# A change to a kernel

A Trainium2 kernel in raw Bass. Each change is traced through the code before it is run; then its result is given, and at the end why.

## The inputs

From the reference program:

~~~python
kernel_name = 'mk_adaln_ffn_d1_seqx_r8_4db4c5'
_drawn_inputs = setup_inputs
def setup_inputs(seed: int=0):
    np.random.seed(seed)
    _w = jnp.asarray
    def _rec_inputs():
        import jax
        import jax.numpy as jnp
        _rk = jax.random.key(seed)
        x = -7.109e-05 + 0.9999 * jax.random.normal(jax.random.fold_in(_rk, 1), (64, 32, 512), jnp.float32)
        _lenS = 32 - jax.random.randint(jax.random.fold_in(_rk, 7), (64,), 0, max(1, 32 // 4) + 1, jnp.int32)
        _lenS2 = 32 - jax.random.randint(jax.random.fold_in(_rk, 8), (64,), 0, max(1, 32 // 4) + 1, jnp.int32)
        itok_B_0_15 = jax.random.randint(jax.random.fold_in(_rk, 11), (64,), 0, 16, jnp.int32)
        return (x, itok_B_0_15)
    x, itok_B_0_15 = _rec_inputs()
    def _L0_cond_setup():
        import jax, jax.numpy as jnp
        import numpy as np
        B, C, T = (64, 32, 512)
        S, D = (16, 32)
        key = jax.random.key(seed)
        k1, k2, k3 = jax.random.split(key, 3)
        x = jax.random.normal(k1, (B, C, T), dtype=jnp.float32)
        condition = jax.random.randint(k2, (B,), 0, S, dtype=jnp.int64)
        bound = float(np.sqrt(6.0 / C))
        weights = jax.random.uniform(k3, (S, C, D), dtype=jnp.float32, minval=-bound, maxval=bound)
        return {'x': x, 'condition': condition, 'weights': weights}
    _L0_cond_all = _L0_cond_setup()
    _L0_cond_in = {k: v for k, v in _L0_cond_all.items() if k in ('weights',)}
    del _L0_cond_all
    def _L0_ffn_setup():
        import jax, jax.numpy as jnp
        import numpy as np
        BATCH, TOK, DIM, OUT = (4, 256, 512, 512)
        E, R, TOP_K = (8, 16, 2)
        SCALING = 16.0 / R
        key = jax.random.key(seed)
        ks = jax.random.split(key, 6)
        return {'x': jax.random.normal(ks[0], (BATCH, TOK, DIM), dtype=jnp.float32), 'W_base': jax.random.normal(ks[1], (OUT, DIM), dtype=jnp.float32) / np.sqrt(DIM), 'b_base': jax.random.normal(ks[2], (OUT,), dtype=jnp.float32) * 0.01, 'W_gate': jax.random.normal(ks[3], (E, DIM), dtype=jnp.float32) * 0.01, 'A': jax.random.normal(ks[4], (E, R, DIM), dtype=jnp.float32) / np.sqrt(DIM), 'B': jax.random.normal(ks[5], (OUT, OUT // OUT * R * 0 + R), dtype=jnp.float32)[None].repeat(E, 0) * 0.0 + jax.random.normal(ks[5], (E, OUT, R), dtype=jnp.float32) * 0.02}
    _L0_ffn_all = _L0_ffn_setup()
    _L0_ffn_in = {k: v for k, v in _L0_ffn_all.items() if k in ('W_base', 'b_base', 'W_gate', 'A', 'B')}
    del _L0_ffn_all
    return {'x': x, 'itok_B_0_15': itok_B_0_15, 'L0_cond_weights': _L0_cond_in['weights'], 'L0_ffn_W_base': _L0_ffn_in['W_base'], 'L0_ffn_b_base': _L0_ffn_in['b_base'], 'L0_ffn_W_gate': _L0_ffn_in['W_gate'], 'L0_ffn_A': _L0_ffn_in['A'], 'L0_ffn_B': _L0_ffn_in['B']}
def setup_inputs(seed=0):
    import zlib
    import numpy as np
    out = dict(_drawn_inputs(seed))
    spreads = {}
    factors = {'L0_ffn_b_base': 8.0}
    for name, (base, spread) in spreads.items():
        noise = np.random.default_rng([zlib.crc32(name.encode()), seed]).standard_normal(out[name].shape)
        drawn = base * np.exp(spread * noise) if base else spread * noise
        out[name] = jnp.asarray(drawn.astype(out[name].dtype))
    for name, factor in factors.items():
        out[name] = (out[name] * factor).astype(out[name].dtype)
    return out
~~~

## The kernel

This version passes the check below.

~~~python
import concourse.bass as bass
from concourse import mybir
from contextlib import ExitStack
def adaln_ffn_kernel(
    nc: bass.Bass,
    x: bass.AP,
    cond: bass.AP,
    cond_w: bass.AP,
    w_all: bass.AP,
    b_lora: bass.AP,
    bias: bass.AP,
    out: bass.AP,
):
    f32 = mybir.dt.float32
    f32r = mybir.dt.float32r
    bf16 = mybir.dt.bfloat16
    i32 = mybir.dt.int32
    u32 = mybir.dt.uint32
    ALU = mybir.AluOpType
    ACT = mybir.ActivationFunctionType
    AXIS = mybir.AxisListType
    P = 128
    BATCHES, C, D = x.shape
    Q = P // C
    TILES = BATCHES // Q
    CHUNKS = D // P
    RANKS = b_lora.shape[0]
    E = w_all.shape[1] - D - RANKS
    R = RANKS // E
    OUT = D
    ROWS = cond_w.shape[0]
    K = ROWS // P
    BASE, H, G = OUT // 2, RANKS // 2, E // 2
    HALF = BASE + H
    ALL = 2 * HALF + E
    SIDE = H + BASE + H + E
    LAST = TILES - 1
    ORDER = [(c, n) for c in range(CHUNKS) for n in range(3)]
    FIRST_ORDER = [(0, 0), (0, 1), (0, 2), (1, 0), (1, 2), (2, 0), (1, 1), (2, 2), (2, 1), (3, 0), (3, 2), (3, 1)]
    SHARED_CHUNK = 1
    STEPS = len(ORDER)
    TURN_AT, LORA_AT = 4, 9
    SECOND_MIX_AT = 4
    TAIL = LAST - 1, LAST
    STEPS_BETWEEN = 8
    TAIL_TURN_AT = 6, 9, 6
    PICKED = 2
    PICK_READY = {(0, 0): 1, (0, K // 2): 2, (1, 0): 3}
    WARM_BEFORE, WARM_BEHIND, WARM_BETWEEN, WARM_AFTER = (512, 512, 512, 256), (512, 512), (128,), ((512,), (128,))
    x_tiles = x.rearrange("(t q) c n -> t (q c) n", q=Q)
    out_tiles = out.rearrange("(t q) c n -> t (q c) n", q=Q)
    batch_cond = cond.rearrange("(q c) t -> c q t", c=C)[0, :, :]
    w_chunks = w_all.rearrange("(c p) n -> c p n", p=P)
    ctx = ExitStack()
    with ctx:
        def sb(name, shape, dt=f32):
            return ctx.enter_context(nc.sbuf_tensor(name, shape, dt))
        def ps(name):
            return ctx.enter_context(nc.psum_tensor(name, [P, 512], f32))
        def sem(name):
            return ctx.enter_context(nc.semaphore(name))
        x_sb = sb("x_sb", [P, TILES, D])
        w_raw = sb("w_raw", [P, CHUNKS, ALL])
        w_hi = sb("w_hi", [P, CHUNKS, ALL], f32r)
        w_lo = sb("w_lo", [P, CHUNKS, ALL], f32r)
        b_raw = sb("b_raw", [P, OUT])
        b_hi = sb("b_hi", [P, OUT], f32r)
        b_lo = sb("b_lo", [P, OUT], f32r)
        bias_sb = sb("bias_sb", [P, OUT])
        ones = nc.const_aps.tensor(1.0, [P, 512], bf16)
        ident = sb("ident", [P, P])
        diag_mask = sb("diag_mask", [P, Q, C])
        channel = sb("channel", [P, 1], i32)
        expert_ids = sb("expert_ids", [P, E])
        first_cond = sb("first_cond", [Q, TILES], i32)
        own_row = sb("own_row", [Q, Q])
        own_cond = sb("own_cond", [Q, PICKED, Q], bf16)
        PARTS = 3
        table = sb("table", [P, PARTS, K, C])
        table_parts = table.ap().bitcast(bf16).rearrange("p s k (d h) -> p s k d h", h=2)[:, :, :, :, 1]
        row_less_channel = sb("row_less_channel", [P, K, C])
        pick = sb("pick", [P, PICKED, K, Q, C], bf16)
        cond_sb = sb("cond_sb", [P, TILES], i32)
        row_ids = sb("row_ids", [P, TILES], i32)
        mixw = sb("mixw", [P, TILES, C])
        mix = [sb(f"mix{i}", [P, Q, C]) for i in range(2)]
        y_hi = [sb(f"y_hi{i}", [P, D], f32r) for i in range(2)]
        y_lo = [sb(f"y_lo{i}", [P, D], f32r) for i in range(2)]
        hw = [sb(f"hw{i}", [P, RANKS]) for i in range(2)]
        hwT_hi = [sb(f"hwT_hi{i}", [P, P], f32r) for i in range(2)]
        hwT_lo = [sb(f"hwT_lo{i}", [P, P], f32r) for i in range(2)]
        top = sb("top", [P, 8])
        top_ids = sb("top_ids", [P, 8], u32)
        one_hot = sb("one_hot", [P, 2, E])
        second = sb("second", [P, 1])
        total = sb("total", [P, 1])
        weight = sb("weight", [P, 1])
        route = sb("route", [P, E])
        y_ps = [ps(f"y_ps{i}") for i in range(2)]
        main_ps = [ctx.enter_context(nc.psum_tensor(f"main_ps{i}", [P, 2, 512], f32)) for i in range(2)]
        hwT_ps = [ps(f"hwT_ps{i}") for i in range(2)]
        cond_ps = main_ps[1][:, 1, 0:PICKED * Q].rearrange("p (t q) -> p t q", t=PICKED)
        picked_ps = [main_ps[t][:, 0, 0:PARTS * C].rearrange("p (s d) -> p s d", s=PARTS) for t in range(PICKED)]
        x_landed = [sem(f"x_landed{t}") for t in range(TILES)]
        mixw_landed = [sem(f"mixw_landed{t}") for t in range(PICKED, TILES)]
        first_cond_landed = sem("first_cond_landed")
        cond_landed = sem("cond_landed")
        table_landed = sem("table_landed")
        w_landed = [sem(f"w_landed{c}") for c in range(CHUNKS)]
        b_landed = sem("b_landed")
        bias_landed = sem("bias_landed")
        own_row_ready = sem("own_row_ready")
        row_less_channel_ready = sem("row_less_channel_ready")
        table_part_ready = sem("table_part_ready")
        channel_ready = sem("channel_ready")
        cleared = sem("cleared")
        mask_cleared = sem("mask_cleared")
        mask_ready = sem("mask_ready")
        experts_ready = sem("experts_ready")
        ident_ready = sem("ident_ready")
        own_cond_ready = sem("own_cond_ready")
        cond_spread = sem("cond_spread")
        pick_ready = sem("pick_ready")
        picked = sem("picked")
        first_mixw_ready = sem("first_mixw_ready")
        rows_ready = sem("rows_ready")
        mix_ready = sem("mix_ready")
        xb_ready = sem("xb_ready")
        w_hi_ready = sem("w_hi_ready")
        w_rest_ready = sem("w_rest_ready")
        w_lo_ready = sem("w_lo_ready")
        b_hi_ready = sem("b_hi_ready")
        b_lo_ready = sem("b_lo_ready")
        first_y_done = sem("first_y_done")
        first_y_hi_ready = sem("first_y_hi_ready")
        first_y_lo_ready = sem("first_y_lo_ready")
        y_done = sem("y_done")
        y_hi_ready = sem("y_hi_ready")
        y_lo_ready = sem("y_lo_ready")
        main_done = sem("main_done")
        top_ready = sem("top_ready")
        ids_ready = sem("ids_ready")
        one_hot_ready = sem("one_hot_ready")
        second_ready = sem("second_ready")
        total_ready = sem("total_ready")
        weight_ready = sem("weight_ready")
        hw_ready = sem("hw_ready")
        hwT_done = sem("hwT_done")
        hwT_hi_ready = sem("hwT_hi_ready")
        hwT_lo_ready = sem("hwT_lo_ready")
        base_done = sem("base_done")
        result_ready = sem("result_ready")
        stored = sem("stored")
        def side_sums(t):
            return main_ps[t % 2][:, 1, 0:SIDE]
        def base_sums(t):
            return [main_ps[t % 2][:, 0, 0:BASE], main_ps[t % 2][:, 1, H:H + BASE]]
        def two_runs(of, step, count):
            first = of[:, 0:count]
            return bass.AP(first.tensor, first.offset, [first.ap[0], [step, 2], [1, count]])
        def first_halves():
            for h, bank in enumerate((y_ps[0], hwT_ps[0])):
                f = slice(h * D // 2, (h + 1) * D // 2)
                yield bank[:, 0:D // 2], y_hi[0][:, f], y_lo[0][:, f]
        block = ctx.enter_context(nc.Block())
        @block.sync
        def _(sp):
            def load_x(t):
                sp.dma_start(x_sb[:, t, :], x_tiles[t, :, :]).then_inc(x_landed[t], 16)
            def load_w(c):
                sp.dma_start(w_raw[:, c, :], w_chunks[c, :, :]).then_inc(w_landed[c], 16)
            sp.dma_start(first_cond[:, :], batch_cond).then_inc(first_cond_landed, 16)
            load_x(0)
            load_w(0)
            load_x(1)
            load_w(1)
            load_w(2)
            load_w(3)
            sp.dma_start(b_raw[:, :], b_lora).then_inc(b_landed, 16)
            load_x(2)
            sp.wait_ge(mixw_landed[0], 16)
            sp.dma_start(bias_sb[:, :], bias.to_broadcast([P, OUT])).then_inc(bias_landed, 16)
            load_x(3)
            for t in range(LAST):
                if t + 4 < TILES:
                    sp.wait_ge(y_done, t + 2)
                    load_x(t + 4)
                sp.wait_ge(result_ready, t + 1)
                sp.dma_start(out_tiles[t, :, :], x_sb[:, t, :]).then_inc(stored, 16)
            sp.wait_ge(result_ready, TILES + 1)
            sp.dma_start(out_tiles[LAST, :, 0:BASE], x_sb[:, LAST, 0:BASE]).then_inc(stored, 16)
            sp.wait_ge(stored, 16 * (TILES + 1))
        @block.gpsimd
        def _(pool):
            pool.memset(own_row[:, :], 0.0).then_inc(cleared, 1)
            pool.wait_ge(cleared, 1)
            pool.affine_select(out=own_row[:, :], in_=own_row[:, :], compare_op=ALU.not_equal,
                               fill=float(C), base=0, pattern=[[-1, Q]], channel_multiplier=1)\
                .then_inc(own_row_ready, 1)
            pool.iota(row_less_channel[:, :, :], [[1, K], [-1, C]], base=0, channel_multiplier=K,
                      allow_small_or_imprecise_dtypes=True).then_inc(row_less_channel_ready, 1)
            pool.wait_ge(own_row_ready, 1)
            pool.wait_ge(row_less_channel_ready, 1)
            for q in range(Q):
                last = pool.iota(channel[q * C:(q + 1) * C, :], [[0, 1]], base=0, channel_multiplier=1)
            last.then_inc(channel_ready, 1)
            pool.wait_ge(channel_ready, 1)
            pool.wait_ge(table_part_ready, 1)
            pool.tensor_tensor(table[:, 2, :, :], table[:, 1, :, :], table_parts[:, 1, :, :],
                               ALU.subtract).then_inc(table_part_ready, 1)
            def gather(t):
                pool.indirect_dma_start(mixw[:, t, :], None, cond_w,
                                        bass.IndirectOffsetOnAxis(row_ids[:, t:t + 1], 0))\
                    .then_inc(mixw_landed[t - PICKED], 16)
            pool.wait_ge(rows_ready, 1)
            gather(2)
            gather(3)
            pool.memset(ident[:, :], 0.0).then_inc(cleared, 1)
            pool.wait_ge(cleared, 2)
            pool.affine_select(out=ident[:, :], in_=ident[:, :], compare_op=ALU.not_equal, fill=1.0,
                               base=0, pattern=[[-1, P]], channel_multiplier=1).then_inc(ident_ready, 1)
            pool.iota(expert_ids[:, :], [[1, E]], base=0, channel_multiplier=0,
                      allow_small_or_imprecise_dtypes=True).then_inc(experts_ready, 1)
            for t in range(4, TILES):
                pool.wait_ge(y_done, t - 2)
                gather(t)
        @block.scalar
        def _(act):
            def split_w(c):
                act.wait_ge(w_landed[c], 16)
                n = slice(0, HALF if c == SHARED_CHUNK else ALL)
                act.activation(w_hi[:, c, n], w_raw[:, c, n], ACT.Copy).then_inc(w_hi_ready, 1)
            def split_y(t):
                act.wait_ge(y_done, t + 1)
                if t >= 2:
                    act.wait_ge(main_done, t - 1)
                act.activation(y_hi[t % 2][:, :], y_ps[t % 2][:, :], ACT.Copy).then_inc(y_hi_ready, 1)
            def exp_second(t):
                act.wait_ge(top_ready, t + 1)
                act.activation(second[:, :], top[:, 0:1], ACT.Exp, bias=top[:, 1:2], scale=-1.0)\
                    .then_inc(second_ready, 1)
            def split_hwT(t):
                act.wait_ge(hwT_done, t + 1)
                if t >= 2:
                    act.wait_ge(base_done, t - 1)
                act.activation(hwT_hi[t % 2][:, :], hwT_ps[t % 2][:, 0:P], ACT.Copy)\
                    .then_inc(hwT_hi_ready, 1)
            act.dma_start(table[:, 0, :, :], cond_w.rearrange("(p k) d -> p k d", k=K)).then_inc(table_landed, 16)
            act.dma_start(cond_sb[:, :], cond).then_inc(cond_landed, 16)
            split_w(0)
            for (y, hi, _), done, ready in zip(first_halves(), (first_y_done, y_done),
                                               (first_y_hi_ready, y_hi_ready)):
                act.wait_ge(done, 1)
                act.activation(hi, y, ACT.Copy).then_inc(ready, 1)
            split_w(1)
            split_w(2)
            split_w(3)
            split_y(1)
            act.wait_ge(b_landed, 16)
            act.activation(b_hi[:, :], b_raw[:, :], ACT.Copy).then_inc(b_hi_ready, 1)
            for t in range(1, TILES):
                exp_second(t - 1)
                if t < LAST:
                    split_y(t + 1)
                split_hwT(t - 1)
            exp_second(LAST)
            split_hwT(LAST)
            act.wait_ge(result_ready, TILES)
            act.dma_start(out_tiles[LAST, :, BASE:OUT], x_sb[:, LAST, BASE:OUT]).then_inc(stored, 16)
        @block.vector
        def _(dve):
            dve.memset(diag_mask[:, :, :], 0.0).then_inc(mask_cleared, 1)
            dve.wait_ge(mask_cleared, 1)
            for q in range(Q):
                last = dve.memset(diag_mask[q * C:(q + 1) * C, q, :], 1.0)
            last.then_inc(mask_ready, 1)
            dve.wait_ge(first_cond_landed, 16)
            dve.wait_ge(own_row_ready, 1)
            dve.tensor_tensor(own_cond[:, :, :], own_row[:, :].unsqueeze(1).to_broadcast([Q, PICKED, Q]),
                              first_cond[:, 0:PICKED].unsqueeze(2).to_broadcast([Q, PICKED, Q]),
                              ALU.mult).then_inc(own_cond_ready, 1)
            dve.wait_ge(table_landed, 16)
            dve.tensor_tensor(table[:, 1, :, :], table[:, 0, :, :], table_parts[:, 0, :, :],
                              ALU.subtract).then_inc(table_part_ready, 1)
            dve.wait_ge(row_less_channel_ready, 1)
            dve.wait_ge(cond_spread, 1)
            def compare(t, rows):
                shape = [P, rows.stop - rows.start, Q, C]
                dve.tensor_tensor(pick[:, t, rows, :, :],
                                  cond_ps[:, t, :].unsqueeze(1).unsqueeze(3).to_broadcast(shape),
                                  row_less_channel[:, rows, :].unsqueeze(2).to_broadcast(shape),
                                  ALU.is_equal).then_inc(pick_ready, 1)
            compare(0, slice(0, K // 2))
            compare(0, slice(K // 2, K))
            compare(1, slice(0, K))
            def select(t):
                if t < PICKED:
                    dve.wait_ge(picked, t + 1)
                    dve.tensor_reduce(mixw[:, t, :], picked_ps[t].rearrange("p s d -> p d s"), AXIS.X, ALU.add)\
                        .then_inc(first_mixw_ready, 1)
                    dve.wait_ge(first_mixw_ready, t + 1)
                    dve.wait_ge(mask_ready, 1)
                else:
                    dve.wait_ge(mixw_landed[t - PICKED], 16)
                if t >= 2:
                    dve.wait_ge(y_done, t - 1)
                dve.tensor_tensor(mix[t % 2][:, :, :],
                                  mixw[:, t, :].unsqueeze(1).to_broadcast([P, Q, C]),
                                  diag_mask[:, :, :], ALU.mult).then_inc(mix_ready, 1)
            def low_w(c):
                dve.wait_ge(w_hi_ready, c + 1)
                dve.tensor_tensor(w_lo[:, c, :], w_raw[:, c, :], w_hi[:, c, :].bitcast(f32),
                                  ALU.subtract).then_inc(w_lo_ready, 1)
            def high_w_rest():
                dve.wait_ge(w_landed[SHARED_CHUNK], 16)
                dve.tensor_copy(w_hi[:, SHARED_CHUNK, HALF:ALL], w_raw[:, SHARED_CHUNK, HALF:ALL])\
                    .then_inc(w_rest_ready, 1)
                dve.wait_ge(w_rest_ready, 1)
            def low_b():
                dve.wait_ge(b_hi_ready, 1)
                dve.tensor_tensor(b_lo[:, :], b_raw[:, :], b_hi[:, :].bitcast(f32), ALU.subtract)\
                    .then_inc(b_lo_ready, 1)
            def low_y(t):
                dve.wait_ge(y_hi_ready, t + 1)
                dve.tensor_tensor(y_lo[t % 2][:, :], y_ps[t % 2][:, :], y_hi[t % 2][:, :].bitcast(f32),
                                  ALU.subtract).then_inc(y_lo_ready, 1)
            def route_tile(t, h, logits):
                dve.wait_ge(main_done, t + 1)
                if t >= 1:
                    dve.wait_ge(second_ready, t)
                dve.max(top[:, :], logits).then_inc(top_ready, 1)
                dve.wait_ge(top_ready, t + 1)
                dve.max_index(top_ids[:, :], top[:, :], logits).then_inc(ids_ready, 1)
                dve.wait_ge(ids_ready, t + 1)
                dve.tensor_tensor(one_hot[:, :, :],
                                  expert_ids[:, :].unsqueeze(1).to_broadcast([P, 2, E]),
                                  top_ids[:, 0:2].unsqueeze(2).to_broadcast([P, 2, E]),
                                  ALU.is_equal).then_inc(one_hot_ready, 1)
                dve.wait_ge(second_ready, t + 1)
                dve.tensor_scalar(total[:, :], second[:, :], 1.0, None, ALU.add).then_inc(total_ready, 1)
                dve.wait_ge(one_hot_ready, t + 1)
                if t >= 1:
                    dve.wait_ge(hw_ready, t)
                dve.scalar_tensor_tensor(out=route[:, :], in0=one_hot[:, 1, :], scalar=second[:, 0:1],
                                         in1=one_hot[:, 0, :], op0=ALU.mult, op1=ALU.add)
                dve.wait_ge(total_ready, t + 1)
                dve.reciprocal(weight[:, :], total[:, :]).then_inc(weight_ready, 1)
                dve.wait_ge(weight_ready, t + 1)
                dve.scalar_tensor_tensor(
                    out=hw[t % 2][:, :].rearrange("p (h e r) -> p h e r", h=2, e=G),
                    in0=h.rearrange("p h (e r) -> p h e r", e=G),
                    scalar=weight[:, 0:1],
                    in1=route[:, :].rearrange("p (h e) -> p h e", h=2).unsqueeze(3).to_broadcast([P, 2, G, R]),
                    op0=ALU.mult, op1=ALU.mult).then_inc(hw_ready, 1)
            def low_hwT(t):
                dve.wait_ge(hwT_hi_ready, t + 1)
                dve.tensor_tensor(hwT_lo[t % 2][:, :], hwT_ps[t % 2][:, 0:P], hwT_hi[t % 2][:, :].bitcast(f32),
                                  ALU.subtract).then_inc(hwT_lo_ready, 1)
            def add_bias(t):
                if t == 0:
                    dve.wait_ge(bias_landed, 16)
                dve.wait_ge(y_done, t + 1)
                dve.tensor_tensor(x_sb[:, t, :], x_sb[:, t, :], bias_sb[:, :], ALU.add).then_inc(xb_ready, 1)
            def finish(t, sums):
                tile = x_sb[:, t, :].rearrange("p (h n) -> p h n", h=2)
                dve.tensor_tensor(tile, sums, tile, ALU.add).then_inc(result_ready, 1)
            select(0)
            dve.wait_ge(cond_landed, 16)
            dve.wait_ge(channel_ready, 1)
            dve.scalar_tensor_tensor(out=row_ids[:, :], in0=cond_sb[:, :], scalar=float(C),
                                     in1=channel[:, 0:1].to_broadcast([P, TILES]),
                                     op0=ALU.mult, op1=ALU.add).then_inc(rows_ready, 1)
            select(1)
            low_w(0)
            for (y, hi, lo), have, ready in zip(first_halves(), (first_y_hi_ready, y_hi_ready),
                                                (first_y_lo_ready, y_lo_ready)):
                dve.wait_ge(have, 1)
                dve.tensor_tensor(lo, y, hi.bitcast(f32), ALU.subtract).then_inc(ready, 1)
            high_w_rest()
            low_w(1)
            low_w(2)
            low_w(3)
            low_y(1)
            select(2)
            dve.wait_ge(experts_ready, 1)
            def route_tail(t):
                side = side_sums(t)
                route_tile(t, two_runs(side, H + BASE, H), side[:, SIDE - E:SIDE])
            for t in range(1, LAST):
                before = main_ps[(t - 1) % 2]
                route_tile(t - 1, before[:, :, BASE:HALF], before[:, 1, HALF:HALF + E])
                if t == 1:
                    low_b()
                if t + 2 < TILES:
                    select(t + 2)
                if t < LAST - 1:
                    low_hwT(t - 1)
                    low_y(t + 1)
                else:
                    low_y(t + 1)
                    low_hwT(t - 1)
                if t < LAST - 2:
                    add_bias(t - 1)
                if t == LAST - 3:
                    add_bias(LAST - 3)
                if t == LAST - 2:
                    add_bias(LAST - 2)
                    add_bias(LAST - 1)
                if t == LAST - 1:
                    add_bias(LAST)
                dve.wait_ge(base_done, t)
                dve.wait_ge(xb_ready, t)
                finish(t - 1, before[:, :, 0:BASE])
            route_tail(LAST - 1)
            low_hwT(LAST - 1)
            route_tail(LAST)
            dve.wait_ge(base_done, LAST)
            dve.wait_ge(xb_ready, TILES)
            finish(LAST - 1, two_runs(main_ps[(LAST - 1) % 2].ap().rearrange("p h n -> p (h n)"), 512 + H, BASE))
            low_hwT(LAST)
            for i, half in enumerate((1, 0)):
                n = slice(half * BASE, (half + 1) * BASE)
                dve.wait_ge(base_done, LAST + i + 1)
                dve.tensor_tensor(x_sb[:, LAST, n], base_sums(LAST)[half], x_sb[:, LAST, n],
                                  ALU.add).then_inc(result_ready, 1)
        @block.tensor
        def _(pe):
            def warm_up(columns):
                for n in columns:
                    pe.matmul(hwT_ps[1][:, 0:n], ones[:, 0:P], ones[:, 0:n], start=True, stop=True)
            def mix_tile(t):
                pe.wait_ge(mix_ready, t + 1)
                pe.wait_ge(x_landed[t], 16)
                if t >= 2:
                    pe.wait_ge(y_lo_ready, t - 1)
                for c in range(CHUNKS):
                    f = slice(c * P, (c + 1) * P)
                    dst = y_ps[t % 2][:, f]
                    if t == 0 and c >= CHUNKS // 2:
                        dst = hwT_ps[0][:, (c - CHUNKS // 2) * P:(c - CHUNKS // 2 + 1) * P]
                    last = pe.matmul(dst, x_sb[:, t, f], mix[t % 2][:, :, :], start=True, stop=True)
                    if t == 0 and c == CHUNKS // 2 - 1:
                        last.then_inc(first_y_done, 1)
                last.then_inc(y_done, 1)
            def operands(c, n, t):
                y, w = ((y_hi, w_hi), (y_hi, w_lo), (y_lo, w_hi))[n]
                return y[t % 2][:, c * P:(c + 1) * P], w[:, c, :]
            def main_step(t, i, c, n):
                y, w = operands(c, n, t)
                for half in range(2):
                    n_cols = HALF + half * E
                    last = pe.matmul(main_ps[t % 2][:, half, 0:n_cols], y,
                                     w[:, half * HALF:half * HALF + n_cols],
                                     start=i == 0, stop=i == STEPS - 1)
                if i == STEPS - 1:
                    last.then_inc(main_done, 1)
            def turn(t):
                pe.wait_ge(hw_ready, t + 1)
                if t >= 2:
                    pe.wait_ge(hwT_lo_ready, t - 1)
                pe.transpose(hwT_ps[t % 2][:, 0:P], hw[t % 2][:, :], ident[:, :]).then_inc(hwT_done, 1)
            def lora(t, sums):
                pe.wait_ge(hwT_lo_ready, t + 1)
                for n, (h, w) in enumerate(((hwT_hi, b_hi), (hwT_hi, b_lo), (hwT_lo, b_hi))):
                    for half in range(2):
                        last = pe.matmul(sums[half], h[t % 2][:, :],
                                         w[:, half * BASE:(half + 1) * BASE],
                                         start=False, stop=n == 2, skip_group_check=True)
                last.then_inc(base_done, 1)
            warm_up(WARM_BEFORE)
            pe.wait_ge(own_cond_ready, 1)
            pe.matmul(cond_ps, ones[0:Q, 0:P], own_cond[:, :, :], start=True, stop=True).then_inc(cond_spread, 1)
            warm_up(WARM_BEHIND)
            pe.wait_ge(table_part_ready, PARTS - 1)
            for t in range(PICKED):
                for k in range(K):
                    if (t, k) in PICK_READY:
                        pe.wait_ge(pick_ready, PICK_READY[t, k])
                    last = pe.matmul(picked_ps[t], pick[:, t, k, :, :], table_parts[:, :, k, :],
                                     start=k == 0, stop=k == K - 1)
                    if (t, k) == (0, K // 2 - 1):
                        warm_up(WARM_BETWEEN)
                last.then_inc(picked, 1)
                warm_up(WARM_AFTER[t])
            mix_tile(0)
            mix_tile(1)
            for i, (c, n) in enumerate(FIRST_ORDER):
                if n == 0:
                    pe.wait_ge(w_hi_ready, c + 1)
                    if c == SHARED_CHUNK:
                        pe.wait_ge(w_rest_ready, 1)
                if n == 1:
                    pe.wait_ge(w_lo_ready, c + 1)
                if i == 0:
                    pe.wait_ge(first_y_hi_ready, 1)
                if (c, n) == (0, 2):
                    pe.wait_ge(first_y_lo_ready, 1)
                if (c, n) == (CHUNKS // 2, 0):
                    pe.wait_ge(y_lo_ready, 1)
                main_step(0, i, c, n)
            pe.wait_ge(ident_ready, 1)
            for t in range(1, LAST - 1):
                if t > 1:
                    mix_tile(t + 1)
                if t == 1:
                    pe.wait_ge(y_hi_ready, 2)
                else:
                    pe.wait_ge(y_lo_ready, t + 1)
                    pe.wait_ge(result_ready, t - 1)
                for i, (c, n) in enumerate(ORDER):
                    if t == 1 and (c, n) == (0, 2):
                        pe.wait_ge(y_lo_ready, 2)
                    if i == SECOND_MIX_AT and t == 1:
                        mix_tile(2)
                    if i == TURN_AT:
                        turn(t - 1)
                    if i == LORA_AT:
                        if t == 1:
                            pe.wait_ge(b_lo_ready, 1)
                        lora(t - 1, [main_ps[(t - 1) % 2][:, half, 0:BASE] for half in range(2)])
                    main_step(t, i, c, n)
            def side_step(t, i):
                y, w = operands(*ORDER[i], t)
                last = pe.matmul(side_sums(t), y, w[:, BASE:ALL], start=i == 0, stop=i == STEPS - 1)
                if i == STEPS - 1:
                    last.then_inc(main_done, 1)
            def base_step(t, i):
                y, w = operands(*ORDER[i], t)
                pe.matmul(base_sums(t)[0], y, w[:, 0:BASE], start=i == 0, stop=i == STEPS - 1)
            one, two = TAIL
            mix_tile(two)
            pe.wait_ge(y_lo_ready, one + 1)
            pe.wait_ge(result_ready, one - 1)
            for i in range(STEPS):
                if i == TAIL_TURN_AT[0]:
                    turn(one - 1)
                side_step(one, i)
            lora(one - 1, [main_ps[(one - 1) % 2][:, half, 0:BASE] for half in range(2)])
            for i in range(STEPS_BETWEEN):
                base_step(one, i)
            pe.wait_ge(y_lo_ready, two + 1)
            pe.wait_ge(result_ready, two - 1)
            for i in range(STEPS):
                if i == TAIL_TURN_AT[1]:
                    turn(one)
                side_step(two, i)
            for i in range(STEPS_BETWEEN, STEPS):
                base_step(one, i)
            lora(one, base_sums(one))
            for i in range(STEPS):
                if i == TAIL_TURN_AT[2]:
                    turn(two)
                base_step(two, i)
            pe.wait_ge(hwT_hi_ready, TILES)
            for half in (1, 0):
                n = slice(half * BASE, (half + 1) * BASE)
                for k, (h, w) in enumerate(((hwT_hi, b_hi), (hwT_hi, b_lo), (hwT_lo, b_hi))):
                    if half == 1 and k == 2:
                        pe.wait_ge(hwT_lo_ready, TILES)
                    last = pe.matmul(base_sums(two)[half], h[two % 2][:, :], w[:, n], start=False, stop=k == 2,
                                     skip_group_check=True)
                last.then_inc(base_done, 1)
def kernel(**inputs):
    import numpy as np
    import concourse.bacc as bacc
    from concourse import mybir as mb
    from concourse.bass_utils import run_bass_kernel_spmd as run
    batches, channels, features = inputs["x"].shape
    quarter = 128 // channels
    ranks = inputs["L0_ffn_A"].shape[0] * inputs["L0_ffn_A"].shape[1]
    half_out, half_e = features // 2, inputs["L0_ffn_A"].shape[0] // 2
    base, gate = np.asarray(inputs["L0_ffn_W_base"]), np.asarray(inputs["L0_ffn_W_gate"])
    down, up = np.asarray(inputs["L0_ffn_A"]), np.asarray(inputs["L0_ffn_B"])
    columns = []
    for h in range(2):
        experts = slice(h * half_e, (h + 1) * half_e)
        columns += [base[h * half_out:(h + 1) * half_out], down[experts].reshape(-1, features)]
    arrays = {
        "x": inputs["x"],
        "cond": np.repeat(np.asarray(inputs["itok_B_0_15"]).reshape(-1, quarter).T, channels, axis=0),
        "cond_w": inputs["L0_cond_weights"].reshape(-1, channels),
        "w_all": np.concatenate(columns + [gate], axis=0).T,
        "b_lora": up.transpose(0, 2, 1).reshape(ranks, -1),
        "bias": inputs["L0_ffn_b_base"].reshape(1, -1),
    }
    arrays = {name: np.ascontiguousarray(a) for name, a in arrays.items()}
    nc = bacc.Bacc("TRN2", target_bir_lowering=False, num_devices=1)
    args = [nc.dram_tensor(name, a.shape, mb.dt.from_np(a.dtype), kind="ExternalInput").ap()
            for name, a in arrays.items()]
    out = nc.dram_tensor("out", (batches, channels, features), mb.dt.float32, kind="ExternalOutput").ap()
    adaln_ffn_kernel(nc, *args, out)
    r = run(nc, [arrays], core_ids=[0])
    return r.results[0]["out"]
~~~

## The check

Each version is built for the chip and then run in the instruction-level simulator with its race detector on. The run must end, and the outputs must be finite and agree with the reference within bounds. A version can fail by a data race, a semaphore race, a deadlock, NaN or inf, wrong values, a read of memory that it has not written, or a refusal by the build. The simulator fills memory that was never written with NaN and refuses most reads of bytes that still belong to an earlier tile. The race detector takes semaphore waits and drains, with what follows from them, as order. Queue order serves between TensorE's matmuls and transposes, except in the row-tile case below; on another engine it does not order a compute instruction's write after an earlier compute instruction's read, whatever the distance. It also counts as data races, when nothing orders them, two engines on one PSUM bank and 32-partition quadrant, reads included; two matmuls from different row tiles of one tiling mode into one bank and quadrant; and two Pool instructions in which different Q7 cores both read or both write the same 16 partitions, the cores being counted from each operand's start partition. A wait on an engine's compute instruction covers its earlier compute instructions. Most reads of SBUF or PSUM bytes last written under another tensor's name are refused, padding included.

## Change 1, to the kernel above

~~~diff
--- before.py
+++ after.py
@@ -150,6 +150,8 @@
         hwT_lo_ready = sem("hwT_lo_ready")
         base_done = sem("base_done")
         result_ready = sem("result_ready")
+        base_begun = sem("base_begun")
+        last_half_ready = sem("last_half_ready")
         stored = sem("stored")
         def side_sums(t):
             return main_ps[t % 2][:, 1, 0:SIDE]
@@ -187,8 +189,8 @@
                     load_x(t + 4)
                 sp.wait_ge(result_ready, t + 1)
                 sp.dma_start(out_tiles[t, :, :], x_sb[:, t, :]).then_inc(stored, 16)
-            sp.wait_ge(result_ready, TILES + 1)
-            sp.dma_start(out_tiles[LAST, :, 0:BASE], x_sb[:, LAST, 0:BASE]).then_inc(stored, 16)
+            sp.wait_ge(result_ready, TILES)
+            sp.dma_start(out_tiles[LAST, :, BASE:OUT], x_sb[:, LAST, BASE:OUT]).then_inc(stored, 16)
             sp.wait_ge(stored, 16 * (TILES + 1))
         @block.gpsimd
         def _(pool):
@@ -265,8 +267,10 @@
                 split_hwT(t - 1)
             exp_second(LAST)
             split_hwT(LAST)
-            act.wait_ge(result_ready, TILES)
-            act.dma_start(out_tiles[LAST, :, BASE:OUT], x_sb[:, LAST, BASE:OUT]).then_inc(stored, 16)
+            act.wait_ge(base_done, LAST + 2)
+            act.activation(x_sb[:, LAST, 0:BASE], base_sums(LAST)[0], ACT.Copy).then_inc(last_half_ready, 1)
+            act.wait_ge(last_half_ready, 1)
+            act.dma_start(out_tiles[LAST, :, 0:BASE], x_sb[:, LAST, 0:BASE]).then_inc(stored, 16)
         @block.vector
         def _(dve):
             dve.memset(diag_mask[:, :, :], 0.0).then_inc(mask_cleared, 1)
@@ -407,22 +411,24 @@
                     add_bias(LAST - 2)
                     add_bias(LAST - 1)
                 if t == LAST - 1:
-                    add_bias(LAST)
+                    dve.tensor_tensor(x_sb[:, LAST, BASE:OUT], x_sb[:, LAST, BASE:OUT], bias_sb[:, BASE:OUT],
+                                      ALU.add).then_inc(xb_ready, 1)
                 dve.wait_ge(base_done, t)
                 dve.wait_ge(xb_ready, t)
                 finish(t - 1, before[:, :, 0:BASE])
             route_tail(LAST - 1)
+            dve.wait_ge(result_ready, LAST - 1)
+            dve.tensor_tensor(base_sums(LAST)[0], x_sb[:, LAST, 0:BASE], bias_sb[:, 0:BASE],
+                              ALU.add).then_inc(base_begun, 1)
             low_hwT(LAST - 1)
             route_tail(LAST)
             dve.wait_ge(base_done, LAST)
             dve.wait_ge(xb_ready, TILES)
             finish(LAST - 1, two_runs(main_ps[(LAST - 1) % 2].ap().rearrange("p h n -> p (h n)"), 512 + H, BASE))
             low_hwT(LAST)
-            for i, half in enumerate((1, 0)):
-                n = slice(half * BASE, (half + 1) * BASE)
-                dve.wait_ge(base_done, LAST + i + 1)
-                dve.tensor_tensor(x_sb[:, LAST, n], base_sums(LAST)[half], x_sb[:, LAST, n],
-                                  ALU.add).then_inc(result_ready, 1)
+            dve.wait_ge(base_done, LAST + 1)
+            dve.tensor_tensor(x_sb[:, LAST, BASE:OUT], base_sums(LAST)[1], x_sb[:, LAST, BASE:OUT],
+                              ALU.add).then_inc(result_ready, 1)
         @block.tensor
         def _(pe):
             def warm_up(columns):
@@ -526,7 +532,8 @@
                     last.then_inc(main_done, 1)
             def base_step(t, i):
                 y, w = operands(*ORDER[i], t)
-                pe.matmul(base_sums(t)[0], y, w[:, 0:BASE], start=i == 0, stop=i == STEPS - 1)
+                pe.matmul(base_sums(t)[0], y, w[:, 0:BASE], start=i == 0 and t != LAST, stop=i == STEPS - 1,
+                          skip_group_check=t == LAST)
             one, two = TAIL
             mix_tile(two)
             pe.wait_ge(y_lo_ready, one + 1)
@@ -547,6 +554,7 @@
             for i in range(STEPS_BETWEEN, STEPS):
                 base_step(one, i)
             lora(one, base_sums(one))
+            pe.wait_ge(base_begun, 1)
             for i in range(STEPS):
                 if i == TAIL_TURN_AT[2]:
                     turn(two)
~~~

### Trace

1. The hunks in order.
- Two new semaphores, `base_begun` and `last_half_ready`.
- SP: the last store waits `result_ready >= TILES` and stores columns `BASE:OUT` of tile LAST.
- ACT: waits `base_done >= LAST + 2`, copies `base_sums(LAST)[0]` into `x_sb[:, LAST, 0:BASE]`, increments and waits `last_half_ready`, stores columns `0:BASE`.
- DVE loop: `add_bias(LAST)` becomes an add on columns `BASE:OUT` only; its `y_done` wait is gone.
- DVE tail: after `route_tail(LAST - 1)`, a wait `result_ready >= LAST - 1`, then x + bias written into PSUM `base_sums(LAST)[0]`, incrementing `base_begun`. The final two-half loop keeps only half 1.
- PE `base_step`: `start` is false throughout for t == LAST.
- PE: `wait_ge(base_begun, 1)` before the `base_step(two, i)` loop.

2. Numbers. C=32, Q=4, TILES=16, LAST=15, D=512, RANKS=128, E=8, BASE=256, H=64, HALF=320, ALL=648, SIDE=392. `base_sums(15)[0]` is `main_ps[1][:, 0, 0:256]`, called bank A below. `main_ps[1][:, 1, :]` is the other bank of that tensor, bank B. The DVE output is fp32 in PSUM and both inputs are in SBUF starting at partition 0, so the operands are legal. The ACT copy reads PSUM and writes SBUF, also legal.

3. Does the seed survive the first matmul without `start`? The Trainium skill, PSUM — Partial Sum Buffer, states that a matmul without `first_mm` adds where the written-bit is set and overwrites where it is clear, that VectorE writes leave the bits alone, and warns that a non-zero seed is lost where a `first_mm` left the bit clear. The last `start=True` into bank A is `main_step(13, 0, ...)` with half 0, which clears bank A's bits and writes columns 0:320 on all 128 partitions, so those bits are set. Later steps and `lora(13)` use `start=False`. Tile 14 uses `main_ps[0]`. `side_step(15, 0)` has `start=True` but writes `main_ps[1][:, 1, 0:392]`, bank B; the zero region is only the bank of the output. `turn` writes `hwT_ps`, separate tensors. So the bits on columns 0:256 of bank A are set and `base_step(15, 0)` adds onto x + bias.

4. Value of half 0. Before: x + bias + sums. Now: seed x + bias, plus twelve base steps, plus the three LoRA matmuls for `half == 0`, all with `start=False`, then copied by ACT. `x_sb[:, 15, 0:256]` is no longer biased in SBUF, so the bias enters once. Only the fp32 summation order differs.

5. Is the seed write ordered after the earlier reader of bank A? `finish(13, before[:, :, 0:BASE])` reads banks A and B on DVE in the trip t=14 and brings `result_ready` to 14. Queue order does not order a write after a read, but `dve.wait_ge(result_ready, LAST - 1)` asks for 14, which is exactly that increment. PE's writes of tile 13 into bank A end with `lora(13)`, covered by `dve.wait_ge(base_done, t)` at t=14.

6. Can another engine be on bank A while DVE writes it? After `route_tail(14)` PE may run `base_step(14)` (`main_ps[0]`), `side_step(15)` (bank B), `turn(14)` (`hwT_ps[0]`) and `lora(14)` (`main_ps[0]`). None is bank A. The first PE write to bank A sits behind `pe.wait_ge(base_begun, 1)`. ACT touches bank A only after `base_done >= 17`. Each half of `main_ps[1]` is 512 fp32, 2 KiB, one whole bank, and `y_ps` before it are whole banks too.

7. Deadlock? DVE reaches the seed after `route_tail(14)`, which needs `main_done >= 15` from `side_step(14, 11)` and `second_ready >= 15` from `exp_second(14)`. ACT reaches that after `split_hwT(13)`, which needs `turn(13)` inside the side steps of tile 14. All come before PE's `base_begun` wait. The wait for `result_ready` 14 is met by DVE's own earlier instruction. No cycle forms.

8. The removed wait `y_done >= 16` in `add_bias(LAST)`. It ordered the write of `x_sb[:, 15, :]` after `mix_tile(15)` read it and after its load. In trip t=14, t < LAST − 1 is false, so `low_y(15)` runs first with `dve.wait_ge(y_hi_ready, 16)`. `y_hi_ready` counts: 1 from the second first-half copy, 2 from `split_y(1)`, and 16 from `split_y(15)`, which waited `y_done >= 16`. `y_done` reaches 16 on the last matmul of `mix_tile(15)`, itself behind `x_landed[15]`. So the order follows through ACT's wait, and it also covers the seed's read of `x_sb[:, 15, 0:256]`. `bias_landed` was waited at `add_bias(0)`.

9. `xb_ready` counts. `add_bias` runs for 0..11 in trips 1..12, for 12 in trip 12, for 13 and 14 in trip 13, and the new add in trip 14 is the sixteenth increment. `dve.wait_ge(xb_ready, TILES)` covers it before the final add reads `x_sb[:, 15, 256:512]`.

10. Final DVE add. `base_done`: `lora(0..13)` give 14, `lora(14)` 15, half 1 gives 16, half 0 gives 17. DVE waits `LAST + 1` = 16 and reads bank B columns 64:320; PE then writes only bank A for half 0. ACT reads bank A after 17. DVE and ACT are on different banks.

11. ACT's write of `x_sb[:, 15, 0:256]` against the seed's read: the seed increments `base_begun`, PE waits on it, and PE's later matmul brings `base_done` to 17, which ACT waits for. PE's read in `mix_tile(15)` is covered by the same wait. The store is issued after `act.wait_ge(last_half_ready, 1)`, so it reads finished data.

12. Stores. `result_ready` gets 14 from the loop, 15 from `finish(14)`, 16 from the half-1 add. SP's loop waits 1..15, then 16 for `BASE:OUT`, written by that add. All increments come from DVE in program order. `stored` gets 15 + 1 + 1 = 17 DMAs, matching `16 * (TILES + 1)`. The two last stores write disjoint columns of `out`.

13. The build and the simulator. The `start=False` group carries `skip_group_check=t == LAST`, so the simulator's group check is turned off on the steps that lack a start; for tile 14 the group starts normally. Bank A is written under the name `main_ps1` throughout, and the seed fills exactly the columns read.

14. Weighing. No race, miscount or cycle was found. The riskiest new access is the accumulation onto the DVE-written seed in bank A, closed by the set bits left by `main_step(13, ...)` and by `pe.wait_ge(base_begun, 1)`. The next is the dropped `y_done` wait, closed by `dve.wait_ge(y_hi_ready, t + 1)` in `low_y(15)`. The version is expected to pass.

Verdict before the run: it passes the check (chance of passing: 88 in 100).

### Result

The version passed the check.

## Why change 1 passed

A near version failed with a data race:

~~~text
PsumBankConflict: PSUM bank conflict (core 0): Activation READ(main_ps1) and the earlier DVE READ(main_ps1) both use PSUM bank 4, partitions 0-31, and nothing orders them: the earlier instruction is DVE instruction #214 and engine Activation is only synchronized with DVE instructions through #212.
Prior Instruction I-834 : DVE TensorCopy wait:S[base_done]>=17 out=[dt.float32@x_sb_set+7808:[[8192, 128], [1, 128]]] in=[dt.float32@main_ps1_set+128:[[1024, 128], [1, 128]]]  update:S[result_ready]++1
[cut]
~~~

From that version to this one:

~~~diff
--- before.py
+++ after.py
@@ -152,5 +152,5 @@
         result_ready = sem("result_ready")
         base_begun = sem("base_begun")
-        quarter_ready = sem("quarter_ready")
+        last_half_ready = sem("last_half_ready")
         stored = sem("stored")
         def side_sums(t):
@@ -192,7 +192,5 @@
             sp.wait_ge(result_ready, TILES)
             sp.dma_start(out_tiles[LAST, :, BASE:OUT], x_sb[:, LAST, BASE:OUT]).then_inc(stored, 16)
-            sp.wait_ge(result_ready, TILES + 1)
-            sp.dma_start(out_tiles[LAST, :, BASE // 2:BASE], x_sb[:, LAST, BASE // 2:BASE]).then_inc(stored, 16)
-            sp.wait_ge(stored, 16 * (TILES + 2))
+            sp.wait_ge(stored, 16 * (TILES + 1))
         @block.gpsimd
         def _(pool):
@@ -271,8 +269,7 @@
             split_hwT(LAST)
             act.wait_ge(base_done, LAST + 2)
-            act.activation(x_sb[:, LAST, 0:BASE // 2], base_sums(LAST)[0][:, 0:BASE // 2], ACT.Copy)\
-                .then_inc(quarter_ready, 1)
-            act.wait_ge(quarter_ready, 1)
-            act.dma_start(out_tiles[LAST, :, 0:BASE // 2], x_sb[:, LAST, 0:BASE // 2]).then_inc(stored, 16)
+            act.activation(x_sb[:, LAST, 0:BASE], base_sums(LAST)[0], ACT.Copy).then_inc(last_half_ready, 1)
+            act.wait_ge(last_half_ready, 1)
+            act.dma_start(out_tiles[LAST, :, 0:BASE], x_sb[:, LAST, 0:BASE]).then_inc(stored, 16)
         @block.vector
         def _(dve):
@@ -421,8 +418,8 @@
                 finish(t - 1, before[:, :, 0:BASE])
             route_tail(LAST - 1)
-            low_hwT(LAST - 1)
             dve.wait_ge(result_ready, LAST - 1)
             dve.tensor_tensor(base_sums(LAST)[0], x_sb[:, LAST, 0:BASE], bias_sb[:, 0:BASE],
                               ALU.add).then_inc(base_begun, 1)
+            low_hwT(LAST - 1)
             route_tail(LAST)
             dve.wait_ge(base_done, LAST)
@@ -433,7 +430,4 @@
             dve.tensor_tensor(x_sb[:, LAST, BASE:OUT], base_sums(LAST)[1], x_sb[:, LAST, BASE:OUT],
                               ALU.add).then_inc(result_ready, 1)
-            dve.wait_ge(base_done, LAST + 2)
-            dve.tensor_copy(x_sb[:, LAST, BASE // 2:BASE], base_sums(LAST)[0][:, BASE // 2:BASE])\
-                .then_inc(result_ready, 1)
         @block.tensor
         def _(pe):
~~~

The last tile's `base_sums(LAST)[0]` lies in PSUM bank 4 (`y_ps` takes two banks, `main_ps0` two more). After `base_done` reaches 17 it has a single reader: `act.activation(x_sb[:, LAST, 0:BASE], base_sums(LAST)[0], ACT.Copy)`. DVE's last add reads `base_sums(LAST)[1]`, the other bank of `main_ps1`. DVE's earlier write into bank 4 reaches ACT through `pe.wait_ge(base_begun, 1)` and then `base_done`.

The near version split this evacuation between two engines. I-834 is its `dve.tensor_copy` of columns `BASE // 2:BASE` (128 columns from `main_ps1_set+128`), waiting on `base_done >= 17`. The instruction line of the Activation read is cut from the message, but ACT's only read of `main_ps1` in that version is the copy of columns `0:BASE // 2`, behind the same count. Both engines are released together, and neither waits on the other.

The rule: two engines on one bank and 32-partition quadrant need ordering, even for reads of disjoint columns. The message applies it, and the Trainium skill, PSUM — Partial Sum Buffer, agrees: a ScalarE read against a VectorE read raised the collision error on trn2.

The second delicate place is the x + bias seed. It survives `start=False` because `main_step` for tile 13 left the written-bits set on columns 0:320, and no later `start=True` touches bank 4. On the chip: not run.

The trace in hindsight. The forecast was right. Steps 6 and 10 closed the risk that the near version exposes: ACT reads bank A only after 17, while DVE's last add reads bank B. Step 3 closed the seed correctly from the written-bit rule. Step 14 ranked the seed and the dropped `y_done` wait first and did not name the single reader of bank A. Step 13 relied on `skip_group_check`; the version passed the check, so nothing refused the steps that lack a start. The pass settles the seed in the simulator only.

To carry over. When a change moves a PSUM evacuation to another engine or splits it between ScalarE and VectorE, check by bank and quadrant, not by columns. Two engines released by the same semaphore count must read different banks or quadrants, or one must wait for the other.
